# A change to a kernel

A Trainium2 kernel in Tile for eight cores. Each change is traced through the code before it is run; then its result is given, and at the end why.

## The inputs

From the reference program:

~~~python
kernel_name = 'mk_adaln_d1_jaxref_r4_9dfe2f'
~~~

The reference program's inputs, by name, type and shape, before any split over the cores:

~~~text
L0_attn_x: bfloat16 [4, 512, 512]
L0_attn_wq_down: bfloat16 [512, 192]
L0_attn_wq_up: bfloat16 [192, 2048]
L0_attn_wq_rope: bfloat16 [192, 1024]
L0_attn_wkv_down: bfloat16 [512, 128]
L0_attn_wk_up: bfloat16 [128, 2048]
L0_attn_wv_up: bfloat16 [128, 2048]
L0_attn_wk_rope: bfloat16 [512, 64]
L0_attn_wo: bfloat16 [2048, 512]
L0_ffn_router_w: bfloat16 [16, 512]
L0_ffn_w_gate: bfloat16 [16, 512, 352]
L0_ffn_w_up: bfloat16 [16, 512, 352]
L0_ffn_w_down: bfloat16 [16, 352, 512]
L0_ffn_sh_gate: bfloat16 [512, 1408]
L0_ffn_sh_up: bfloat16 [512, 1408]
L0_ffn_sh_down: bfloat16 [1408, 512]
L0_ffn_sh_gate_w: bfloat16 [512, 1]
L0_c: bfloat16 [4, 512]
L0_wmod: bfloat16 [512, 3072]
~~~

## The kernel

This version passes the check below.

~~~python
import numpy as np
import ml_dtypes
import concourse.bass as bass
import concourse.tile as tile
from concourse import mybir
from concourse.libnrt import CoreAddress, get_dma_mask_from_physical
from concourse.replica_groups import logical_to_physical_core_id
BF = mybir.dt.bfloat16
F32 = mybir.dt.float32
ACT = mybir.ActivationFunctionType
ALU = mybir.AluOpType
AX = mybir.AxisListType
NH, HD, RD, QR, KVR = 16, 128, 64, 192, 128
E, IM, ISH = 16, 352, 1408
EPS = 1e-5
ASCALE = 1.0 / float(np.sqrt(HD + RD))
def input_shard_spec():
    return {
        "L0_attn_x": (("core_a", "core_b"), None, None),
        "L0_c": (("core_a", "core_b"), None),
    }
def _slot_tiles(par):
    return [par, 1 - par, 3 - par, 2 + par]
def _tables():
    inv = 1.0 / 10000.0 ** (np.arange(0, RD, 2, dtype=np.float32) / RD)
    out = np.zeros((2, 128, 1792), np.float32)
    for par in range(2):
        tiles = _slot_tiles(par)
        pos = np.concatenate([np.arange(128) + 128 * t for t in tiles])
        fr = np.outer(inv, pos.astype(np.float32))
        out[par, :, 0:512] = np.tile(np.cos(fr), (4, 1))
        out[par, :, 512:1024] = np.tile(np.sin(fr), (4, 1))
        q0 = np.arange(128) + 128 * tiles[0]
        q1 = np.arange(128) + 128 * tiles[2]
        out[par, :, 1024:1280] = np.where(pos[None, :256] > q0[:, None], -1e30, 0.0)
        out[par, :, 1280:1792] = np.where(pos[None, :] > q1[:, None], -1e30, 0.0)
    return out.astype(ml_dtypes.bfloat16)
NCST = 610
def _consts():
    a = np.zeros((128, NCST), np.float32)
    a[:, 0:128] = np.eye(128)
    a[:, 128:256] = np.triu(np.ones((128, 128)))
    a[:, 256:384] = 1.0
    a[:, 384:480] = np.arange(96)[None, :]
    a[:, 480:482] = np.arange(128)[:, None] + np.array([0, 128])[None, :]
    a[:, 482:610] = 4.0 * (np.arange(128)[:, None] == np.arange(128)[None, :] % 16)
    return a.astype(ml_dtypes.bfloat16)
CAP = 96
UPW = 2848
NB = 10
def kernel(tc, ins, outs):
    nc = tc.nc
    PE = mybir.EngineType.PE
    x_d = ins["L0_attn_x"]
    out_d = outs[0]
    pid = nc.sync.partition_id()
    par = pid % 2
    cst_d = nc.inline_tensor(_consts(), name="cst_c")
    tab_d = nc.inline_tensor(_tables(), name="tab_c")
    def pool(name, bufs=1, side="left"):
        return tc.alloc_tile_pool(name=name, bufs=bufs, side=side)
    cp = pool("const")
    shp = pool("shw")
    srl = pool("shr")
    atp = pool("attn")
    rot = pool("rot", bufs=2)
    stp = pool("start", side="right")
    srot = pool("srot", bufs=2, side="right")
    mm = nc.tensor.matmul
    ps = tc.alloc_tile_pool(name="ps", bufs=1, space=bass.MemoryType.PSUM)
    TAGS = {"S0": 1, "S1": 1, "S2": 1, "S3": 1, "pt": 2, "pol": 1, "pso": 1}
    def bank(tag, name, shape=(128, 512), dt=F32):
        return ps.tile(list(shape), dt, name=name, tag=tag, bufs=TAGS[tag])
    turn = [0]
    def any_bank(shape, dt, name):
        turn[0] += 1
        return bank(("S0", "S1", "pt", "S2", "S3", "pt")[turn[0] % 6], name, shape, dt)
    cst = cp.tile([128, NCST], BF, name="cst")
    ident, triu, ones, iota = cst[:, 0:128], cst[:, 128:256], cst[:, 256:384], cst[:, 384:480]
    tokid, rep16 = cst[:, 480:482], cst[0:16, 482:610]
    c_sb = stp.tile([128, 4], BF, name="c_sb")
    x_sb = cp.tile([128, 4, 512], BF, name="x_sb")
    masks = atp.tile([128, 768], BF, name="masks")
    tabs = stp.tile([128, 1024], BF, name="tabs")
    wm = stp.tile([128, 4, 1024], BF, name="wm")
    wm2 = atp.tile([128, 4, 2048], BF, name="wm2")
    wmv = ins["L0_wmod"].rearrange("(p k) n -> p k n", k=4)
    nc.scalar.dma_start(c_sb[:], ins["L0_c"][0, :].rearrange("(p k) -> p k", k=4))
    nc.scalar.dma_start(wm[:, 0, :], wmv[:, 0, 0:1024])
    offs = [par * 128, (1 - par) * 128, (3 - par) * 128, (2 + par) * 128]
    for s in range(4):
        nc.sync.dma_start(x_sb[:, s, :], x_d[0, bass.ds(offs[s], 128), :])
    nc.sync.dma_start(cst[:], cst_d[:, :])
    nc.sync.dma_start(wm[:, 1:4, :], wmv[:, 1:4, 0:1024])
    wkvd = stp.tile([128, 4, 128], BF, name="wkvd")
    nc.sync.dma_start(wkvd[:], ins["L0_attn_wkv_down"].rearrange("(p k) n -> p k n", k=4))
    wkr = stp.tile([128, 4, 64], BF, name="wkr")
    nc.sync.dma_start(wkr[:], ins["L0_attn_wk_rope"].rearrange("(p k) n -> p k n", k=4))
    wqd0 = stp.tile([128, 4, 192], BF, name="wqd0")
    nc.sync.dma_start(wqd0[:], ins["L0_attn_wq_down"].rearrange("(p k) n -> p k n", k=4))
    wku = stp.tile([128, 2048], BF, name="wku")
    nc.sync.dma_start(wku[:], ins["L0_attn_wk_up"][:, :])
    wqu1 = stp.tile([128, 2048], BF, name="wqu1")
    wqu2 = stp.tile([128, 2048], BF, name="wqu2")
    def load_wqu(c):
        nc.sync.dma_start(wqu1[:, c], ins["L0_attn_wq_up"][0:128, c])
        nc.sync.dma_start(wqu2[0:64, c], ins["L0_attn_wq_up"][128:192, c])
        nc.sync.dma_start(wqu2[64:128, c], ins["L0_attn_wq_up"][128:192, c])
    load_wqu(slice(0, 512))
    nc.sync.dma_start(tabs[:], tab_d[bass.ds(par, 1), :, 0:1024].rearrange("o p n -> (o p) n"))
    wqr1 = stp.tile([128, 1024], BF, name="wqr1")
    wqr2 = stp.tile([128, 1024], BF, name="wqr2")
    nc.sync.dma_start(wqr1[:], ins["L0_attn_wq_rope"][0:128, :])
    nc.sync.dma_start(wqr2[0:64, :], ins["L0_attn_wq_rope"][128:192, :])
    nc.sync.dma_start(wqr2[64:128, :], ins["L0_attn_wq_rope"][128:192, :])
    nc.sync.dma_start(masks[:], tab_d[bass.ds(par, 1), :, 1024:1792].rearrange("o p n -> (o p) n"))
    load_wqu(slice(512, 2048))
    nc.sync.dma_start(wm2[:], wmv[:, :, 1024:3072])
    rw = cp.tile([16, 512], BF, name="rw")
    nc.sync.dma_start(rw[:], ins["L0_ffn_router_w"][:, :])
    tokf = cp.tile([128, 2], F32, name="tokf")
    nc.gpsimd.tensor_copy(tokf[:], tokid)
    sgw = cp.tile([128, 4], BF, name="sgw")
    nc.sync.dma_start(sgw[:], ins["L0_ffn_sh_gate_w"].rearrange("(p k) o -> p (k o)", k=4))
    wvu = atp.tile([128, 2048], BF, name="wvu")
    nc.sync.dma_start(wvu[:], ins["L0_attn_wv_up"][:, :])
    wo = atp.tile([128, 16, 512], BF, name="wo")
    nc.sync.dma_start(wo[:], ins["L0_attn_wo"].rearrange("(h p) n -> p h n", p=128))
    shg = shp.tile([128, 2 * UPW], BF, name="shg", tag="sh0", bufs=1)[:, 0:5632].rearrange("p (k n) -> p k n", k=4)
    shu = shp.tile([128, 2 * UPW], BF, name="shu", tag="sh1", bufs=1)[:, 0:5632].rearrange("p (k n) -> p k n", k=4)
    shd = shp.tile([128, 2 * UPW], BF, name="shd", tag="sh2", bufs=1)[:, 0:5632].rearrange("p (j n) -> p j n", j=11)
    nc.sync.dma_start(shg, ins["L0_ffn_sh_gate"].rearrange("(p k) n -> p k n", k=4))
    nc.sync.dma_start(shu, ins["L0_ffn_sh_up"].rearrange("(p k) n -> p k n", k=4))
    nc.sync.dma_start(shd, ins["L0_ffn_sh_down"].rearrange("(j p) n -> p j n", p=128))
    modT = cp.tile([128, 4, 4], F32, name="modT")
    ga_b = atp.tile([128, 512], F32, name="ga_b")
    gb_b = cp.tile([128, 512], F32, name="gb_b")
    x1 = cp.tile([128, 2, 512], F32, name="x1")
    h2n = cp.tile([128, 2, 512], BF, name="h2n")
    h2T = cp.tile([128, 256, 4], BF, name="h2T")
    st = cp.tile([128, 6, 6], F32, name="st")
    mv = cp.tile([128, 6, 2], F32, name="mv")
    rstd = cp.tile([128, 6], F32, name="rstd")
    mhalf = cp.tile([128, 4], F32, name="mhalf")
    nc.gpsimd.memset(mhalf[:], -0.5)
    warm = cp.tile([128, 1], F32, name="warm")
    nc.gpsimd.memset(warm[:], 1.0)
    nc.gpsimd.tensor_tensor(out=warm[:], in0=warm[:], in1=mhalf[:, 0:1], op=ALU.pow)
    ash = cp.tile([128, 11, 256], BF, name="ash")
    rwT = cp.tile([128, 4, 17], BF, name="rwT")
    scb = cp.tile([128, 4, 128], BF, name="scb")
    sc = cp.tile([128, 4], BF, name="sc")
    def ln_rstd(i0, n):
        r = rstd[:, i0:i0 + n]
        nc.gpsimd.tensor_scalar(out=r, in0=mv[:, i0:i0 + n, 1], scalar1=EPS, scalar2=1.0, op0=ALU.add, op1=ALU.mult)
        nc.gpsimd.tensor_tensor(out=r, in0=r, in1=mhalf[:, 0:n], op=ALU.pow)
    core_order = tc.manual_schedule(engines={PE, mybir.EngineType.DVE, mybir.EngineType.Activation, mybir.EngineType.Pool})
    core_order.__enter__()
    wup = stp.tile([128, 512], BF, name="wup")
    nc.vector.memset(wup[:], 0.0)
    pwu = bank("pt", "pwu")
    def keep_warm(n):
        for i in range(n):
            mm(pwu[:], wup[:, 0:128], wup[:], start=True, stop=True)
    keep_warm(25)
    scf = stp.tile([128, 4], F32, name="scf")
    xn = stp.tile([128, 4, 512], BF, name="xn")
    hT = stp.tile([128, 4, 512], BF, name="hT")
    epsc = stp.tile([128, 1], F32, name="epsc")
    nc.vector.memset(epsc[:], EPS)
    nc.scalar.activation(scf[:], c_sb[:], ACT.Exp, scale=-1.0)
    nc.vector.tensor_scalar(out=scf[:], in0=scf[:], scalar1=1.0, scalar2=None, op0=ALU.add)
    nc.vector.reciprocal(scf[:], scf[:])
    nc.vector.tensor_tensor(out=sc[:], in0=c_sb[:], in1=scf[:], op=ALU.mult)
    for s in range(4):
        nc.vector.bn_stats(st[:, s, :], x_sb[:, s, :])
        nc.vector.bn_aggr(mv[:, s, :], st[:, s, :])
    std = stp.tile([128, 4], F32, name="std")
    nc.scalar.activation(std[:], mv[:, 0:4, 1], ACT.Sqrt, bias=epsc[:, 0:1], scale=1.0)
    nc.scalar.activation(scf[:], scf[:], ACT.Exp)
    nc.vector.reciprocal(rstd[:, 0:4], std[:])
    for s in range(4):
        nc.vector.tensor_scalar(out=xn[:, s, :], in0=x_sb[:, s, :], scalar1=mv[:, s, 0:1], scalar2=rstd[:, s:s + 1], op0=ALU.subtract, op1=ALU.mult)
    xnv = xn[:].rearrange("p s (h f) -> p s f h", f=4)
    def mod_cols(w, first, tag="pol", later=False):
        psm = bank(tag, "psm", (128, 8))
        wk = w.rearrange("p k (m h f) -> p k m f h", m=2, f=4)
        for mi in range(2):
            for f in range(4):
                for k in range(4):
                    mm(psm[:, mi * 4 + f:mi * 4 + f + 1], wk[:, k, mi, f, :], sc[:, k:k + 1], start=(k == 0), stop=(k == 3))
        def put():
            nc.vector.tensor_copy(modT[:, first, :], psm[:, 0:4])
            nc.vector.tensor_scalar(out=modT[:, first + 1, :], in0=psm[:, 4:8], scalar1=1.0, scalar2=None, op0=ALU.add)
        return put if later else put()
    pst = [bank(f"S{f}", "pst", (128, 512), BF) for f in range(4)]
    for s in range(4):
        for f in range(4):
            nc.tensor.transpose(pst[f][:, s * 128:(s + 1) * 128], xnv[:, s, f, :], ident)
        if s == 1:
            mod_cols(wm[:], 0)
    keep_warm(4)
    for f in range(4):
        if f % 2 == 0:
            nc.vector.tensor_scalar(out=hT[:, f, :], in0=pst[f][:], scalar1=modT[:, 1, f:f + 1], scalar2=modT[:, 0, f:f + 1], op0=ALU.mult, op1=ALU.add)
        else:
            nc.scalar.activation(hT[:, f, :], pst[f][:], ACT.Identity, bias=modT[:, 0, f:f + 1], scale=modT[:, 1, f:f + 1])
    wkrA = stp.tile([128, 4, 2, 4, 32], BF, name="wkrA")
    wqd = stp.tile([128, 4, 128], BF, name="wqd")
    for j in range(2):
        nc.gpsimd.tensor_copy(wqd[:, :, j * 64:(j + 1) * 64], wqd0[:, :, 128:192])
    for j in range(4):
        nc.gpsimd.tensor_copy(wkrA[:, :, :, j, :], wkr[:].rearrange("p k (two d) -> p k two d", two=2))
    cosT = tabs[:, 0:512]
    sinT = tabs[:, 512:1024]
    csq = stp.tile([128, 2, 2, 256], BF, name="csq")
    for ab in range(2):
        nc.gpsimd.tensor_copy(csq[:, 0, ab, :].rearrange("p (s t) -> p s t", s=2), cosT.rearrange("p (s t) -> p s t", s=4)[:, 0::2, :])
        nc.gpsimd.tensor_copy(csq[:, 1, ab, :].rearrange("p (s t) -> p s t", s=2), sinT.rearrange("p (s t) -> p s t", s=4)[:, 0::2, :])
    w1v = stp.tile([128, 4, 2, 128], BF, name="w1v")
    w2v = stp.tile([128, 4, 128], BF, name="w2v")
    for ab in range(2):
        nc.gpsimd.tensor_copy(w1v[:, :, ab, :].rearrange("p g (j d) -> p g j d", d=32),
                              wqr1[:].rearrange("p (g j two d) -> p two g j d", g=4, j=4, two=2)[:, ab, :, :, :])
    for ab in range(2):
        r = slice(64 * ab, 64 * ab + 64)
        nc.gpsimd.tensor_copy(w2v[r, :, :].rearrange("p g (j d) -> p g j d", d=32),
                              wqr2[r, :].rearrange("p (g j two d) -> p two g j d", g=4, j=4, two=2)[:, ab, :, :, :])
    for k in range(4):
        nc.gpsimd.tensor_copy(scb[:, k, :], sc[:, k:k + 1].to_broadcast([128, 128]))
    kvT = atp.tile([128, 512], BF, name="kvT")
    psk = bank("pso", "psk")
    for f in range(4):
        mm(psk[:], wkvd[:, f, :], hT[:, f, :], start=(f == 0), stop=(f == 3))
    nc.scalar.copy(kvT[:], psk[:])
    ql1 = stp.tile([128, 256], BF, name="ql1")
    ql2 = stp.tile([128, 256], BF, name="ql2")
    hown = hT[:].rearrange("p f (s t) -> p f s t", s=4)
    psq = bank("pol", "psq")
    for f in range(4):
        mm(psq[:, 0:256], wqd0[:, f, 0:128], hown[:, f, 0::2, :], start=(f == 0), stop=(f == 3))
    for f in range(4):
        mm(psq[:, 256:512], wqd[:, f, :], hown[:, f, 0::2, :], start=(f == 0), stop=(f == 3))
    nc.scalar.copy(ql1[:], psq[:, 0:256])
    nc.vector.tensor_copy(ql2[:], psq[:, 256:512])
    kr = atp.tile([128, 2, 512], BF, name="kr")
    kps = []
    def k_rope(ab):
        p = bank(f"S{ab}", "psr")
        for f in range(4):
            mm(p[:], wkrA[:, f, ab, :, :].rearrange("p a b -> p (a b)"), hT[:, f, :], start=(f == 0), stop=(f == 3))
        kps.append(p)
    wkT = stp.tile([128, 16, 128], BF, name="wkT")
    def wk_trans(g):
        pw = bank("pt", "pw", (128, 512), BF)
        for j in range(4):
            h = 4 * g + j
            nc.tensor.transpose(pw[:, j * 128:(j + 1) * 128], wku[:, h * 128:(h + 1) * 128], ident)
        o = wkT[:, 4 * g:4 * g + 4, :].rearrange("p a b -> p (a b)")
        if g >= 2:
            nc.scalar.copy(o, pw[:])
        else:
            nc.vector.tensor_copy(o, pw[:])
    qr = atp.tile([128, 4, 2, 256], BF, name="qr")
    qabs = atp.tile([128, 16, 256], BF, name="qabs")
    def q_rope(gp, tags):
        pr = [bank(tags[ab], "pr") for ab in range(2)]
        for i in range(2):
            for ab in range(2):
                mm(pr[ab][:, i * 256:(i + 1) * 256], w1v[:, 2 * gp + i, ab, :], ql1[:], start=(i == 0), stop=False, skip_group_check=True)
        for i in range(2):
            for ab in range(2):
                r = slice(64 * ab, 64 * ab + 64)
                mm(pr[ab][:, i * 256:(i + 1) * 256], w2v[r, 2 * gp + i, :], ql2[r, :], start=False, stop=True, skip_group_check=True, tile_position=(64 * ab, 0))
        qraw[gp] = rope_raw(pr)
    qraw = {}
    def rope_raw(pr, raw=None, abs_=(0, 1)):
        if raw is None:
            raw = srot.tile([128, 2, 512], BF, name="raw", bufs=3)
        for ab in abs_:
            nc.scalar.copy(raw[:, ab, :], pr[ab][:])
        return raw
    def rope_mul(eng, raw, tq, tab, c, ab):
        n = c.stop - c.start
        for cs in range(2):
            eng.tensor_tensor(out=tq[:, 2 * ab + cs, 0:n], in0=raw[:, ab, c], in1=tab[cs][:, 0:n], op=ALU.mult)
    def rope_sum(eng, tq, o0, o1, n):
        eng.tensor_tensor(out=o0, in0=tq[:, 0, 0:n], in1=tq[:, 3, 0:n], op=ALU.subtract)
        eng.tensor_tensor(out=o1, in0=tq[:, 2, 0:n], in1=tq[:, 1, 0:n], op=ALU.add)
    bg = []
    def bg_run(n):
        for _ in range(min(n, len(bg))):
            bg.pop(0)()
    def q_turn_bg(g):
        c = slice(256 * (g % 2), 256 * (g % 2) + 256)
        raw = qraw[g // 2]
        tq = srot.tile([128, 4, 256], BF, name="tqq")
        for ab in range(2):
            for cs in range(2):
                bg.append(lambda ab=ab, cs=cs: nc.gpsimd.tensor_tensor(out=tq[:, 2 * ab + cs, :], in0=raw[:, ab, c], in1=csq[:, cs, 0, :], op=ALU.mult))
        bg.append(lambda: nc.gpsimd.tensor_tensor(out=qr[:, g, 0, :], in0=tq[:, 0, :], in1=tq[:, 3, :], op=ALU.subtract))
        bg.append(lambda: nc.gpsimd.tensor_tensor(out=qr[:, g, 1, :], in0=tq[:, 2, :], in1=tq[:, 1, :], op=ALU.add))
    def q_turn(g, eng):
        c = slice(256 * (g % 2), 256 * (g % 2) + 256)
        tq = srot.tile([128, 4, 256], BF, name="tqq")
        for ab in range(2):
            rope_mul(eng, qraw[g // 2], tq, [csq[:, cs, 0, :] for cs in range(2)], c, ab)
        rope_sum(eng, tq, qr[:, g, 0, :], qr[:, g, 1, :], 256)
    qcs = {}
    def q_content(g, tags):
        pq = [bank(tags[b], "pq") for b in range(2)]
        for j in range(4):
            h = 4 * g + j
            mm(pq[j % 2][:, (j // 2) * 256:(j // 2 + 1) * 256], wqu1[:, h * 128:(h + 1) * 128], ql1[:], start=(j < 2), stop=False, skip_group_check=True)
        for j in range(4):
            h = 4 * g + j
            r = slice(64 * (j % 2), 64 * (j % 2) + 64)
            mm(pq[j % 2][:, (j // 2) * 256:(j // 2 + 1) * 256], wqu2[r, h * 128:(h + 1) * 128], ql2[r, :], start=False, stop=True, skip_group_check=True, tile_position=(64 * (j % 2), 0))
        qc = srot.tile([128, 2, 512], BF, name="qc")
        nc.scalar.copy(qc[:, 0, :], pq[0][:])
        nc.vector.tensor_copy(qc[:, 1, :], pq[1][:])
        qcs[g] = qc
    def q_absorb(g, tags):
        for b in range(2):
            pq2 = bank(tags[b], "pq2")
            for i in range(2):
                mm(pq2[:, i * 256:(i + 1) * 256], wkT[:, 4 * g + 2 * i + b, :], qcs[g][:, b, i * 256:(i + 1) * 256], start=True, stop=True)
            o = qabs[:, 4 * g + b:4 * g + b + 3:2, :]
            i_ = pq2[:].rearrange("p (i t) -> p i t", i=2)
            if b == 0 or g < 2:
                nc.scalar.copy(o, i_)
            else:
                nc.vector.tensor_copy(o, i_)
    kvt = atp.tile([128, 4, 128], BF, name="kvt")
    def kv_trans():
        pst2 = bank("pt", "pst2", (128, 512), BF)
        for s in range(4):
            nc.tensor.transpose(pst2[:, s * 128:(s + 1) * 128], kvT[:, s * 128:(s + 1) * 128], ident)
        nc.vector.tensor_copy(kvt[:].rearrange("p a b -> p (a b)"), pst2[:])
    wk_trans(0)
    kv_trans()
    k_rope(0)
    kraw = rope_raw(kps, None, (0,))
    ktq = xn
    rope_mul(nc.vector, kraw, ktq, [cosT, sinT], slice(0, 512), 0)
    wk_trans(1)
    k_rope(1)
    rope_raw(kps, kraw, (1,))
    q_content(0, ("S2", "S3"))
    rope_mul(nc.vector, kraw, ktq, [cosT, sinT], slice(0, 512), 1)
    q_rope(0, ("S0", "S1"))
    rope_sum(nc.vector, ktq, kr[:, 0, :], kr[:, 1, :], 512)
    q_absorb(0, ("pol", "pso"))
    wk_trans(2)
    q_turn(0, nc.vector)
    q_content(1, ("S2", "S3"))
    wk_trans(3)
    ew = {}
    wd = {}
    late = {}
    def load_up(e, t, eng):
        eng.memset(t[:, 2816:2848], 0.0)
        nc.sync.dma_start(t[:, 0:1408].rearrange("p (k n) -> p k n", k=4), ins["L0_ffn_w_gate"][e].rearrange("(p k) n -> p k n", k=4))
        nc.sync.dma_start(t[:, 1408:2816].rearrange("p (k n) -> p k n", k=4), ins["L0_ffn_w_up"][e].rearrange("(p k) n -> p k n", k=4))
        ew[e] = t
    def load_down(e, t):
        v = t.rearrange("p (j n) -> p j n", j=3)
        nc.sync.dma_start(v[:, 0:2, :], ins["L0_ffn_w_down"][e, 0:256, :].rearrange("(j p) n -> p j n", p=128))
        nc.sync.dma_start(v[0:96, 2, :], ins["L0_ffn_w_down"][e, 256:352, :])
        wd[e] = v
    def start_experts():
        late["p"] = pool("expw", side="right")
        for e in range(NB):
            load_up(e, late["p"].tile([128, 2 * 1536], BF, name=f"ew{e}", tag=f"ew{e}", bufs=1)[:], nc.gpsimd)
    groups = [(1, 0), (0, 0), (1, 1), (1, 2), (1, 3), (0, 1), (0, 2), (0, 3)]
    LATE = 1
    NG = len(groups)
    T = {}
    WQ = {0: 256, 1: 512}
    def s_main(i, j):
        if i >= NG:
            return
        qt, g = groups[i]
        W = WQ[qt]
        T["S", i, j] = bank(f"S{j}", "S")
        mm(T["S", i, j][:, 0:W], qabs[:, 4 * g + j, qt * 128:(qt + 1) * 128], kvT[:, 0:W], start=True, stop=False)
    def s_rope(i):
        if i >= NG:
            return
        qt, g = groups[i]
        W = WQ[qt]
        for ab in range(2):
            for j in range(4):
                r = slice(32 * j, 32 * j + 32)
                mm(T["S", i, j][:, 0:W], qr[r, g, ab, qt * 128:(qt + 1) * 128], kr[r, ab, 0:W], start=False, stop=(ab == 1), tile_position=(32 * j, 0))
        T["P", i] = []
        T["D", i] = []
        T["n", i] = rot.tile([128, 4], F32, name="nmax", bufs=3)
        T["r", i] = rot.tile([128, 4], F32, name="rs", bufs=3)
        T["rr", i] = rot.tile([128, 4], F32, name="rr", bufs=3)
    def row_max(i, j):
        qt, g = groups[i]
        W = WQ[qt]
        mask = masks[:, 0:256] if qt == 0 else masks[:, 256:768]
        T["sm", i, j] = rot.tile([128, 512], F32, name="sm", bufs=3)
        nc.vector.tensor_tensor_reduce(out=T["sm", i, j][:, 0:W], in0=T["S", i, j][:, 0:W], in1=mask, scale=-ASCALE, scalar=1e30, op0=ALU.add, op1=ALU.min, accum_out=T["n", i][:, j:j + 1])
    def row_exp(i, j):
        W = WQ[groups[i][0]]
        pr_ = rot.tile([128, 512], BF, name="pr_", bufs=7)
        nc.scalar.activation(pr_[:, 0:W], T["sm", i, j][:, 0:W], ACT.Exp, bias=T["n", i][:, j:j + 1], scale=-1.0, accum_out=T["r", i][:, j:j + 1])
        T["P", i].append(pr_)
    def row_diag(i, j):
        rr = T["rr", i]
        nc.vector.reciprocal(rr[:, j:j + 1], T["r", i][:, j:j + 1])
        dg = rot.tile([128, 128], BF, name="dg", bufs=7)
        nc.gpsimd.tensor_scalar(out=dg[:], in0=ident, scalar1=rr[:, j:j + 1], scalar2=1.0, op0=ALU.mult, op1=ALU.mult)
        T["D", i].append(dg)
        bg_run(2 if j == 2 else 1)
    def p_trans(i, j):
        if not 0 <= i < NG:
            return
        qt, g = groups[i]
        W = WQ[qt]
        nk = W // 128
        if j == 0:
            T["PT", i] = rot.tile([128, 4, 4, 128], BF, name="PT")
        pt = bank("pt", "pt")
        for t in range(nk):
            mm(pt[:, t * 128:(t + 1) * 128], T["P", i][j][:, t * 128:(t + 1) * 128], T["D", i][j][:], start=True, stop=True)
        eng = nc.scalar.copy if j == 2 else nc.vector.tensor_copy
        eng(T["PT", i][:, 0:nk, j, :], pt[:, 0:W].rearrange("p (t q) -> p t q", q=128))
    def av(i):
        qt, g = groups[i]
        nk = WQ[qt] // 128
        pol = bank("pol", "pol")
        for t in range(nk):
            mm(pol[:], kvt[:, t, :], T["PT", i][:, t, :, :].rearrange("p a b -> p (a b)"), start=(t == 0), stop=(t == nk - 1))
        T["pol", i] = pol
    def av_out(i):
        ol = rot.tile([128, 512], BF, name="ol")
        nc.scalar.copy(ol[:], T["pol", i][:])
        T["ol", i] = ol
    def vup(i):
        qt, g = groups[i]
        poh = bank("pol", "poh")
        for j in range(4):
            mm(poh[:, j * 128:(j + 1) * 128], wvu[:, (4 * g + j) * 128:(4 * g + j + 1) * 128], T["ol", i][:, j * 128:(j + 1) * 128], start=True, stop=True)
        oh = ash[:, 9:11, :].rearrange("p a b -> p (a b)") if i == LATE else rot.tile([128, 512], BF, name="oh")[:]
        nc.scalar.copy(oh, poh[:])
        T["oh", i] = oh
    def wout(i, j, late=False):
        if not 0 <= i < NG or (i == LATE and not late):
            return
        qt, g = groups[i]
        if g == 0 and j == 0:
            T["pso"] = bank("pso", "pso")
        mm(T["pso"][:], T["oh", i][:, j * 128:(j + 1) * 128], wo[:, 4 * g + j, :], start=(g == 0 and j == 0), stop=(g == 3 and j == 3))
        if g == 3 and j == 3:
            t1 = rot.tile([128, 512], F32, name="sgn", bufs=1)
            nc.vector.tensor_tensor(out=t1[:], in0=T["pso"][:], in1=ga_b[:], op=ALU.mult)
            T["t1", qt] = t1
    def residual(qt):
        nc.vector.tensor_tensor(out=x1[:, qt, :], in0=T["t1", qt][:], in1=x_sb[:, 2 * qt, :], op=ALU.add)
        nc.vector.bn_stats(st[:, 4 + qt, :], x1[:, qt, :])
        nc.vector.bn_aggr(mv[:, 4 + qt, :], st[:, 4 + qt, :])
        ln_rstd(4 + qt, 1)
    def ln_out(qt):
        nc.vector.tensor_scalar(out=h2n[:, qt, :], in0=x1[:, qt, :], scalar1=mv[:, 4 + qt, 0:1], scalar2=rstd[:, 4 + qt:5 + qt], op0=ALU.subtract, op1=ALU.mult)
    h2v = h2n[:].rearrange("p s (h f) -> p s f h", f=4)
    def h2_trans(s, tags):
        for h in range(2):
            pst = bank(tags[h], "pst3", (128, 2, 128), BF)
            for f in range(2):
                nc.tensor.transpose(pst[:, f, :], h2v[:, s, 2 * h + f, :], ident)
            for f in range(2):
                k = 2 * h + f
                o = h2T[:, s * 128:(s + 1) * 128, k]
                if h == 0:
                    nc.vector.tensor_scalar(out=o, in0=pst[:, f, :], scalar1=modT[:, 3, k:k + 1], scalar2=modT[:, 2, k:k + 1], op0=ALU.mult, op1=ALU.add)
                else:
                    nc.scalar.activation(o, pst[:, f, :], ACT.Identity, bias=modT[:, 2, k:k + 1], scale=modT[:, 3, k:k + 1])
    def gate_raw(off, gt):
        psg = bank("pt", "psg")
        for k in range(4):
            mm(psg[:], scb[:, k, :], wm2[:, k, off:off + 512], start=(k == 0), stop=(k == 3))
        return lambda: nc.scalar.mul(gt[:], psg[:], 2.0)
    def gate_fix(gt, tmp):
        nc.scalar.activation(tmp[:], gt[:], ACT.Abs)
        nc.vector.tensor_scalar(out=gt[:], in0=gt[:], scalar1=0.0, scalar2=0.5, op0=ALU.is_ge, op1=ALU.subtract)
        nc.vector.scalar_tensor_tensor(out=gt[:], in0=tmp[:], scalar=0.5, in1=gt[:], op0=ALU.max, op1=ALU.mult)
    def mod2():
        put = mod_cols(wm2[:, :, 512:1536], 2, "pt", True)
        prw = bank("pt", "prw", (128, 4, 16), BF)
        for f in range(4):
            nc.tensor.transpose(prw[:, f, :], rw[:].rearrange("e (h f) -> e f h", f=4)[:, f, :], ident[0:16, 0:16])
        def out():
            put()
            nc.vector.tensor_copy(rwT[:, :, 0:16], prw[:])
            nc.vector.tensor_copy(rwT[:, :, 16:17], sgw[:].rearrange("p (k o) -> p k o", o=1))
        return out
    def shared_up(s, j):
        pg = any_bank([128, 2, 128], F32, "pgs")
        for w, W in enumerate((shg, shu)):
            for f in range(4):
                mm(pg[:, w, :], W[:, f, j * 128:(j + 1) * 128], h2T[:, s * 128:(s + 1) * 128, f], start=(f == 0), stop=(f == 3))
        sl = srl.tile([128, 128], BF, name="sls", bufs=3)
        nc.scalar.activation(sl[:], pg[:, 0, :], ACT.Silu)
        nc.vector.tensor_tensor(out=ash[:, j, s * 128:(s + 1) * 128], in0=pg[:, 1, :], in1=sl[:], op=ALU.mult)
    for j in range(4):
        s_main(0, j)
    q_absorb(1, ("pol", "pso"))
    s_rope(0)
    q_rope(1, ("pol", "pso"))
    for i in range(NG):
        mid = 2 <= i
        row_max(i, 0)
        row_exp(i, 0)
        if i > 0:
            row_diag(i - 1, 3)
        p_trans(i - 1, 0)
        row_max(i, 1)
        p_trans(i - 1, 1)
        if mid:
            av(i - 2)
            av_out(i - 2)
        if i == 1:
            q_absorb(2, ("pol", "pso"))
        s_main(i + 1, 0)
        row_exp(i, 1)
        p_trans(i - 1, 2)
        s_main(i + 1, 1)
        if i == 2:
            q_absorb(3, ("pso", "pt"))
        row_max(i, 2)
        row_exp(i, 2)
        if i == 0:
            mod2()()
            q_content(2, ("pol", "pso"))
            gates = [gate_raw(0, ga_b)]
        wout(i - 3, 0)
        row_max(i, 3)
        row_diag(i, 0)
        wout(i - 3, 1)
        p_trans(i - 1, 3)
        s_main(i + 1, 2)
        if i == 0:
            gates.append(gate_raw(1536, gb_b))
        if mid:
            vup(i - 2)
        row_diag(i, 1)
        if i == 1:
            q_content(3, ("pol", "pso"))
        wout(i - 3, 2)
        wout(i - 3, 3)
        row_exp(i, 3)
        if i == 0:
            for g in gates:
                g()
        s_main(i + 1, 3)
        s_rope(i + 1)
        row_diag(i, 2)
        if i == 0:
            q_turn(1, nc.vector)
        if i < 2:
            q_turn_bg(2 + i)
        if i == 3:
            bg_run(99)
            srot.release()
            stp.release()
            start_experts()
        if i == 5:
            gate_fix(ga_b, rot.tile([128, 512], F32, name="sgn", bufs=1))
    row_diag(7, 3)
    residual(1)
    ln_out(1)
    core_order.__exit__(None, None, None)
    pe_order = tc.manual_schedule(engines={PE, mybir.EngineType.Pool})
    pe_order.__enter__()
    av(6)
    av_out(6)
    p_trans(7, 0)
    p_trans(7, 1)
    for j in range(4):
        wout(LATE, j, True)
    p_trans(7, 2)
    p_trans(7, 3)
    wout(5, 0)
    wout(5, 1)
    vup(6)
    wout(5, 2)
    wout(5, 3)
    h2_trans(1, ("S0", "S1"))
    av(7)
    av_out(7)
    for j in range(4):
        wout(6, j)
    shared_up(1, 0)
    vup(7)
    shared_up(1, 1)
    for j in range(4):
        wout(7, j)
    residual(0)
    ln_out(0)
    shared_up(1, 2)
    rot.release()
    atp.release()
    fp = pool("ffn")
    fr = pool("ffnr", bufs=2)
    for e in range(0, 9, 3):
        t = fp.tile([128, 3 * 1536], BF, name=f"wd{e}")
        for q in range(3):
            load_down(e + q, t[:, 1536 * q:1536 * (q + 1)])
    lg = fp.tile([128, 2, 17], F32, name="lg")
    m8 = fp.tile([128, 2, 8], F32, name="m8")
    dl = fp.tile([128, 2, 16], F32, name="dl")
    ex = fp.tile([128, 2, 16], F32, name="ex")
    exs = fp.tile([128, 2], F32, name="exs")
    mk = fp.tile([128, 2, 16], BF, name="mk")
    pm = fp.tile([128, 2, 16], F32, name="pm")
    s4 = fp.tile([128, 2], F32, name="s4")
    comb = fp.tile([128, 2, 16], BF, name="comb")
    sg = fp.tile([128, 2], F32, name="sg")
    posm = fp.tile([128, 2, 16], BF, name="posm")
    most = fp.tile([128, 1], mybir.dt.int32, name="most")
    posi = fp.tile([128, 3, 2, 16], mybir.dt.int32, name="posi")
    lo = fp.tile([128, 2, 16, 16], BF, name="lo")
    hi = fp.tile([128, 2, 16, 6], BF, name="hi")
    ix16 = fp.tile([16, 96], BF, name="ix16")
    ix = fp.tile([128, 96], mybir.dt.uint16, name="ix")
    hs = fp.tile([128, 16, 96, 4], BF, name="hs", tag="big", bufs=1)
    Sw = fp.tile([128, 2, 3, 16, 32], BF, name="Sw")
    def route_logits():
        plg = any_bank([128, 2, 17], F32, "plg")
        for s in range(2):
            for f in range(4):
                mm(plg[:, s, :], h2T[:, s * 128:(s + 1) * 128, f], rwT[:, f, :], start=(f == 0), stop=(f == 3))
        nc.vector.tensor_copy(lg[:], plg[:])
        for s in range(2):
            nc.vector.max(m8[:, s, :], lg[:, s, 0:16])
        nc.vector.tensor_tensor(out=mk[:], in0=lg[:, :, 0:16], in1=m8[:, :, 3:4].to_broadcast([128, 2, 16]), op=ALU.is_ge)
        nc.vector.tensor_tensor(out=dl[:], in0=lg[:, :, 0:16], in1=m8[:, :, 0:1].to_broadcast([128, 2, 16]), op=ALU.subtract)
        nc.scalar.activation(dl[:], dl[:], ACT.Tanh, scale=0.5)
    def route_pos():
        pcs = any_bank([128, 2, 16], F32, "pcs")
        mm(pcs[:, 0, :], triu, mk[:, 0, :], start=True, stop=True)
        mm(pcs[:, 1, :], ones, mk[:, 0, :], start=True, stop=False)
        mm(pcs[:, 1, :], triu, mk[:, 1, :], start=False, stop=True)
        nc.vector.tensor_tensor(out=posm[:], in0=pcs[:], in1=mk[:], op=ALU.mult)
        nc.vector.tensor_scalar(out=posi[:, 0, :, :], in0=posm[:], scalar1=-1.0, scalar2=None, op0=ALU.add)
        nc.vector.tensor_scalar(out=posi[:, 1, :, :], in0=posi[:, 0, :, :], scalar1=15, scalar2=None, op0=ALU.bitwise_and)
        nc.vector.tensor_scalar(out=posi[:, 2, :, :], in0=posi[:, 0, :, :], scalar1=4, scalar2=None, op0=ALU.arith_shift_right)
        for o, n, k in ((hi, 6, 2), (lo, 16, 1)):
            io = iota[:, 0:n].rearrange("p (a b r) -> p a b r", a=1, b=1).to_broadcast([128, 2, 16, n])
            pw = posi[:, k, :, :].rearrange("p s (e q) -> p s e q", q=1).to_broadcast([128, 2, 16, n])
            nc.vector.tensor_tensor(out=o[:], in0=io, in1=pw, op=ALU.is_equal)
        for s in range(2):
            nc.vector.tensor_scalar(out=hi[:, s, :, :], in0=hi[:, s, :, :], scalar1=tokf[:, s:s + 1], scalar2=None, op0=ALU.mult)
        nc.vector.tensor_scalar(out=posm[:], in0=posm[:], scalar1=-1.0, scalar2=None, op0=ALU.add)
        nc.vector.reduce_max(most[:], pcs[:, 1, :], axis=AX.X)
    def route_index(part):
        if part == 0:
            pix = any_bank([16, 96], F32, "pix")
            for e in range(E):
                for s in range(2):
                    mm(pix[:, 6 * e:6 * e + 6], lo[:, s, e, :], hi[:, s, e, :], start=(s == 0), stop=(s == 1))
            nc.vector.tensor_copy(ix16[:], pix[:])
        else:
            pix = any_bank([128, 96], F32, "pix2")
            mm(pix[:], rep16, ix16[:], start=True, stop=True)
            nc.vector.tensor_copy(ix[:], pix[:])
    def gather(e):
        nc.gpsimd.indirect_copy(hs[:, e:e + 2, :, :].rearrange("p e r f -> p (e r) f"), h2T[:], ix[:, 6 * e:6 * e + 12], True)
    def route_weights():
        nc.vector.tensor_scalar(out=ex[:], in0=dl[:], scalar1=-1.0, scalar2=1.0, op0=ALU.mult, op1=ALU.add)
        nc.vector.reciprocal(ex[:], ex[:])
        nc.vector.scalar_tensor_tensor(out=ex[:], in0=dl[:], scalar=1.0, in1=ex[:], op0=ALU.add, op1=ALU.mult)
        nc.vector.tensor_tensor(out=pm[:], in0=ex[:], in1=mk[:], op=ALU.mult)
        nc.vector.reduce_sum(exs[:], ex[:], axis=AX.X)
        nc.vector.reduce_sum(s4[:], pm[:], axis=AX.X)
        nc.vector.scalar_tensor_tensor(out=s4[:], in0=exs[:], scalar=1e-9, in1=s4[:], op0=ALU.mult, op1=ALU.max)
        nc.vector.reciprocal(s4[:], s4[:])
        nc.vector.tensor_tensor(out=comb[:], in0=pm[:], in1=s4[:].rearrange("p (s o) -> p s o", o=1).to_broadcast([128, 2, 16]), op=ALU.mult)
        nc.scalar.activation(sg[:], lg[:, :, 16], ACT.Tanh, scale=0.5)
        nc.vector.tensor_scalar(out=sg[:], in0=sg[:], scalar1=1.0, scalar2=0.5, op0=ALU.add, op1=ALU.mult)
    def one_hot(s, i):
        io = iota[:, 32 * i:32 * i + 32].rearrange("p (o r) -> p o r", o=1).to_broadcast([128, 16, 32])
        pw = posm[:, s, :].rearrange("p (e q) -> p e q", q=1).to_broadcast([128, 16, 32])
        cw = comb[:, s, :].rearrange("p (e q) -> p e q", q=1).to_broadcast([128, 16, 32])
        S = fr.tile([128, 16, 32], BF, name="S")
        nc.vector.tensor_tensor(out=S[:], in0=io, in1=pw, op=ALU.is_equal)
        nc.vector.tensor_tensor(out=Sw[:, s, i, :, :], in0=S[:], in1=cw, op=ALU.mult)
    acc = fp.tile([128, 2, 512], F32, name="acc")
    def shared_down(s):
        py = bank(("pol", "pso")[s], "py")
        for j in range(11):
            mm(py[:], ash[:, j, s * 128:(s + 1) * 128], shd[:, j, :], start=(j == 0), stop=(j == 10))
        return py
    def shared_out(s, py):
        nc.vector.scalar_tensor_tensor(out=acc[:, s, :], in0=py[:], scalar=sg[:, s:s + 1], in1=gb_b[:], op0=ALU.mult, op1=ALU.mult)
        nc.vector.tensor_tensor(out=acc[:, s, :], in0=acc[:, s, :], in1=x1[:, s, :], op=ALU.add)
    gate_fix(gb_b, fp.tile([128, 512], F32, name="gtmp"))
    for j in range(3, 11):
        shared_up(1, j)
    py1 = shared_down(1)
    h2_trans(0, ("pt", "pt"))
    route_logits()
    for j in range(11):
        shared_up(0, j)
        if j == 1:
            route_pos()
        if j == 6:
            route_index(0)
        if j == 9:
            route_index(1)
            for e in range(0, E, 2):
                gather(e)
            route_weights()
    for k in range(2):
        t = shp.tile([128, 2 * UPW], BF, name=f"up{k}", tag=f"sh{k}", bufs=1)
        for q in range(2):
            load_up(NB + 2 * k + q, t[:, UPW * q:UPW * (q + 1)], nc.vector)
    py0 = shared_down(0)
    t = shp.tile([128, 2 * UPW], BF, name="up2", tag="sh2", bufs=1)
    for q in range(2):
        load_up(NB + 4 + q, t[:, UPW * q:UPW * (q + 1)], nc.vector)
    shared_out(1, py1)
    shared_out(0, py0)
    STt = fp.tile([128, 12, 2, 128], BF, name="STt")
    def slot_trans(i):
        pstw = any_bank([128, 4, 2, 128], BF, "pstw")
        for qd in range(4):
            for s in range(2):
                nc.tensor.transpose(pstw[:, qd, s, :], Sw[:, s, i, 4 * qd:4 * qd + 4, :].rearrange("p a b -> p (a b)"), ident)
        if i == 1:
            nc.scalar.copy(STt[:, i::3, :, :], pstw[:])
        else:
            nc.vector.tensor_copy(STt[:, i::3, :, :], pstw[:])
    ae = {}
    def overflow():
        ov = fp.tile([128, 8192], BF, name="ov", tag="big", bufs=1)
        ovw = ov[:, 0:2816]
        ovd = ov[:, 2816:4352].rearrange("p (j n) -> p j n", j=3)
        ova = ov[:, 4352:5120].rearrange("p (j n) -> p j n", j=3)
        ovs = ov[:, 5120:5376]
        ovy = fr.tile([128, 512], F32, name="ovy", bufs=1)
        ovc = fr.tile([128, 2, 16], F32, name="ovc", bufs=1)
        with tc.If(n_most > CAP):
            nc.vector.scalar_tensor_tensor(out=ovc[:], in0=posm[:], scalar=CAP - 0.5, in1=comb[:], op0=ALU.is_gt, op1=ALU.mult)
            with tc.For_i(0, E) as e:
                nc.scalar.dma_start(ovw[:, 0:1408].rearrange("p (k n) -> p k n", k=4), ins["L0_ffn_w_gate"][bass.ds(e, 1)].rearrange("o (p k) n -> p (o k) n", k=4))
                nc.scalar.dma_start(ovw[:, 1408:2816].rearrange("p (k n) -> p k n", k=4), ins["L0_ffn_w_up"][bass.ds(e, 1)].rearrange("o (p k) n -> p (o k) n", k=4))
                nc.scalar.dma_start(ovd[:, 0:2, :], ins["L0_ffn_w_down"][bass.ds(e, 1), 0:256, :].rearrange("o (j p) n -> p (o j) n", p=128))
                nc.scalar.dma_start(ovd[0:96, 2, :], ins["L0_ffn_w_down"][bass.ds(e, 1), 256:352, :].rearrange("o p n -> (o p) n"))
                for j in range(3):
                    m = 128 if j < 2 else 96
                    pgu = bank("pol", "pgu", (128, 2, 256))
                    for w in range(2):
                        for f in range(4):
                            c = 1408 * w + f * IM + j * 128
                            mm(pgu[0:m, w, :], ovw[:, c:c + m], h2T[:, :, f], start=(f == 0), stop=(f == 3))
                    nc.scalar.activation(ovs[0:m, :], pgu[0:m, 0, :], ACT.Silu)
                    nc.vector.tensor_tensor(out=ova[0:m, j, :], in0=pgu[0:m, 1, :], in1=ovs[0:m, :], op=ALU.mult)
                for s in range(2):
                    pd = bank("pso", "pd")
                    for j in range(3):
                        k = 128 if j < 2 else 96
                        mm(pd[:], ova[0:k, j, s * 128:(s + 1) * 128], ovd[0:k, j, :], start=(j == 0), stop=(j == 2))
                    nc.vector.scalar_tensor_tensor(out=ovy[:], in0=pd[:], scalar=ovc[:, s, bass.ds(e, 1)], in1=gb_b[:], op0=ALU.mult, op1=ALU.mult)
                    nc.vector.tensor_tensor(out=acc[:, s, :], in0=acc[:, s, :], in1=ovy[:], op=ALU.add)
    def expert_up(e):
        pg = any_bank([128, 3, 96], F32, "pg")
        pu = any_bank([128, 3, 96], F32, "pu")
        for p_, o in ((pg, 0), (pu, 1408)):
            for j in range(3):
                for f in range(4):
                    c = o + f * IM + j * 128
                    mm(p_[:, j, :], ew[e][:, c:c + 128], hs[:, e, :, f], start=(f == 0), stop=(f == 3))
        sl = fr.tile([128, 3, 96], BF, name="sle", bufs=3)
        nc.scalar.activation(sl[:], pg[:], ACT.Silu)
        a = fp.tile([128, 3, 96], BF, name=f"ae{e}")
        nc.vector.tensor_tensor(out=a[:], in0=pu[:], in1=sl[:], op=ALU.mult)
        ae[e] = a
    for e in range(E):
        expert_up(e)
        if e < 4:
            t = late["p"].tile([128, 2 * 1536], BF, name=f"wdx{e}", tag=f"ew{e}", bufs=1)
            for q in range(2):
                if 9 + 2 * e + q < E:
                    load_down(9 + 2 * e + q, t[:, 1536 * q:1536 * (q + 1)])
        if 2 <= e < 8:
            one_hot((e - 2) % 2, (e - 2) // 2)
        if e in (6, 8, 10):
            slot_trans((e - 6) // 2)
    n_most = nc.values_load(most[127:128, 0:1], engines=mybir.ALL_ENGINES, min_val=0, max_val=256)
    overflow()
    every = fp.tile([128, 8, 2, 2, 256], BF, name="every", tag="big", bufs=1)
    for c in range(2):
        for r in range(1, 8):
            nc.gpsimd.memset(every[:, r, c, :, :], 0.0)
    pacc = [bank(("pol", "pso")[s], f"pacc{s}", (128, 2, 256)) for s in range(2)]
    tiles = [(qd, i) for qd in range(4) for i in range(3)]
    ys = {}
    def down(c, n):
        py = any_bank([128, 2, 256], F32, "pyq")
        for u in range(2):
            qd, i = tiles[2 * n + u]
            for j in range(3):
                k = 128 if j < 2 else 96
                for q in range(4):
                    e = 4 * qd + q
                    mm(py[32 * q:32 * q + 32, u, :], ae[e][0:k, j, 32 * i:32 * i + 32], wd[e][0:k, j, c * 256:(c + 1) * 256], start=(j == 0), stop=(j == 2), tile_position=(0, 32 * q))
        y = fr.tile([128, 2, 256], BF, name="y", bufs=8)
        for u in range(2):
            nc.vector.tensor_tensor(out=y[:, u, :], in0=py[:, u, :], in1=gb_b[:, c * 256:(c + 1) * 256], op=ALU.mult)
        ys[n] = y
    def scatter(c, n, s):
        for u in range(2):
            mm(pacc[s][:, c, :], STt[:, 2 * n + u, s, :], ys[n][:, u, :], start=(n == 0 and u == 0), stop=(n == 5 and u == 1))
    def finish(c, s):
        nc.vector.tensor_tensor(out=every[:, 0, c, s, :], in0=pacc[s][:, c, :], in1=acc[:, s, c * 256:(c + 1) * 256], op=ALU.add)
    def send(c, ss, sem):
        w = every[:, :, c, ss, :]
        for arm in tc.SwitchCoreId([mybir.EngineType.Pool], n=128):
            r = arm.logical % 8
            to, ca = peer(arm.logical - r, arm.node_id_4)
            if r != 0:
                cc.remote_dma(w[:, r], w[:, 0], remote_sem=sem, pid=ca.pnc, routing_id=ca.rid,
                              dma_engine_mask=get_dma_mask_from_physical(int(arm) % 128, to))
            else:
                n_in = 0
                for r2 in range(1, 8):
                    fr2 = logical_to_physical_core_id(arm.logical + r2, arm.node_id_4)
                    n_in += bin(get_dma_mask_from_physical(fr2, to)).count("1")
                cc.wait_inc(sem, n_in, acquire=[w[:, 1:8]])
    def store(c, s):
        for pr2 in range(2):
            t = _slot_tiles(pr2)[2 * s]
            eng = nc.sync if pr2 == 0 else nc.scalar
            eng.dma_start(out_d[:, t * 128:(t + 1) * 128, c * 256:(c + 1) * 256].rearrange("b p n -> p b n"), every[:, pr2::2, c, s, :])
    def peer(k, node):
        phys = logical_to_physical_core_id(k, node)
        return phys, CoreAddress.from_physical(phys)
    with tc.collective(replica_groups=[list(range(8))], shared_outs=[every[:]], sems=3) as cc:
        cc.wait_entry_barrier(synchronizes=[every[:, 1:8, :, :, :]])
        for n in range(3):
            down(0, n)
        for n in range(3, 6):
            down(0, n)
        for n in range(6):
            for s in range(2):
                scatter(0, n, s)
        for n in range(3):
            down(1, n)
        for s in range(2):
            finish(0, s)
        send(0, slice(0, 2), cc.sems[0])
        for n in range(3, 6):
            down(1, n)
        for s in range(2):
            for n in range(6):
                scatter(1, n, s)
            finish(1, s)
            send(1, slice(s, s + 1), cc.sems[1 + s])
            if s == 0:
                for s2 in range(2):
                    store(0, s2)
            store(1, s)
    pe_order.__exit__(None, None, None)
    ps.release()
    fr.release()
    fp.release()
    late["p"].release()
    srl.release()
    shp.release()
    cp.release()
~~~

## The check

Each version is built for the chip and then run in the instruction-level simulator with its race detector on. The run must end, and the outputs must be finite and agree with the reference within bounds. A version can fail by a data race, a semaphore race, a deadlock, NaN or inf, wrong values, a read of memory that it has not written, or a refusal by the build. The simulator fills memory that was never written with NaN and refuses most reads of bytes that still belong to an earlier tile. Tile gives a tile its slot at its first write; tiles of one tag take their slots in the order in which the code first writes them, while other ready work may be reordered; a deadlock over slots is found when the kernel is built. The race detector takes semaphore waits and drains, with what follows from them, as order. Queue order serves between TensorE's matmuls and transposes, except in the row-tile case below; on another engine it does not order a compute instruction's write after an earlier compute instruction's read, whatever the distance. It also counts as data races, when nothing orders them, two engines on one PSUM bank and 32-partition quadrant, reads included; two matmuls from different row tiles of one tiling mode into one bank and quadrant; and two Pool instructions in which different Q7 cores both read or both write the same 16 partitions, the cores being counted from each operand's start partition. A wait on an engine's compute instruction covers its earlier compute instructions. Most reads of SBUF or PSUM bytes last written under another tensor's name are refused, padding included.

## Change 1, to the kernel above

~~~diff
--- before.py
+++ after.py
@@ -484,9 +484,10 @@
         for k in range(4):
             mm(psg[:], scb[:, k, :], wm2[:, k, off:off + 512], start=(k == 0), stop=(k == 3))
         return lambda: nc.scalar.mul(gt[:], psg[:], 2.0)
-    def gate_fix(gt, tmp):
+    def gate_sign(gt, tmp):
         nc.scalar.activation(tmp[:], gt[:], ACT.Abs)
         nc.vector.tensor_scalar(out=gt[:], in0=gt[:], scalar1=0.0, scalar2=0.5, op0=ALU.is_ge, op1=ALU.subtract)
+    def gate_mul(gt, tmp):
         nc.vector.scalar_tensor_tensor(out=gt[:], in0=tmp[:], scalar=0.5, in1=gt[:], op0=ALU.max, op1=ALU.mult)
     def mod2():
         put = mod_cols(wm2[:, :, 512:1536], 2, "pt", True)
@@ -539,6 +540,11 @@
             gates = [gate_raw(0, ga_b)]
         wout(i - 3, 0)
         row_max(i, 3)
+        if i == 5:
+            gtmp = rot.tile([128, 512], F32, name="sgn", bufs=1)
+            gate_sign(ga_b, gtmp)
+        if i == 6:
+            gate_mul(ga_b, gtmp)
         row_diag(i, 0)
         wout(i - 3, 1)
         p_trans(i - 1, 3)
@@ -568,8 +574,6 @@
             srot.release()
             stp.release()
             start_experts()
-        if i == 5:
-            gate_fix(ga_b, rot.tile([128, 512], F32, name="sgn", bufs=1))
     row_diag(7, 3)
     residual(1)
     ln_out(1)
@@ -622,6 +626,7 @@
     sg = fp.tile([128, 2], F32, name="sg")
     posm = fp.tile([128, 2, 16], BF, name="posm")
     most = fp.tile([128, 1], mybir.dt.int32, name="most")
+    cnt = fp.tile([128, 16], mybir.dt.int32, name="cnt")
     posi = fp.tile([128, 3, 2, 16], mybir.dt.int32, name="posi")
     lo = fp.tile([128, 2, 16, 16], BF, name="lo")
     hi = fp.tile([128, 2, 16, 6], BF, name="hi")
@@ -657,6 +662,7 @@
             nc.vector.tensor_scalar(out=hi[:, s, :, :], in0=hi[:, s, :, :], scalar1=tokf[:, s:s + 1], scalar2=None, op0=ALU.mult)
         nc.vector.tensor_scalar(out=posm[:], in0=posm[:], scalar1=-1.0, scalar2=None, op0=ALU.add)
         nc.vector.reduce_max(most[:], pcs[:, 1, :], axis=AX.X)
+        nc.vector.tensor_scalar(out=cnt[:], in0=pcs[:, 1, :], scalar1=1.0, scalar2=float(CAP), op0=ALU.max, op1=ALU.min)
     def route_index(part):
         if part == 0:
             pix = any_bank([16, 96], F32, "pix")
@@ -668,6 +674,17 @@
             pix = any_bank([128, 96], F32, "pix2")
             mm(pix[:], rep16, ix16[:], start=True, stop=True)
             nc.vector.tensor_copy(ix[:], pix[:])
+    sin_, sout = {}, {}
+    def route_shapes():
+        _, n = nc.values_load_multi_w_load_instructions(cnt[127:128, :], engines=[PE], min_val=1, max_val=CAP,
+                                                        skip_runtime_bounds_check_because="clamped to 1..CAP by the vector engine")
+        four, one = nc.tensor.to_reg(4), nc.tensor.to_reg(1)
+        rest = [(one, one)] * 3
+        for e in range(0, E, 2):
+            regs = [nc.tensor.shape_register(2 * e + k) for k in range(4)]
+            nc.tensor.move_shape(regs, [[(four, n[e])] + rest, [(one, n[e])] + rest, [(four, n[e + 1])] + rest, [(one, n[e + 1])] + rest])
+            for k in range(2):
+                sin_[e + k], sout[e + k] = regs[2 * k], regs[2 * k + 1]
     def gather(e):
         nc.gpsimd.indirect_copy(hs[:, e:e + 2, :, :].rearrange("p e r f -> p (e r) f"), h2T[:], ix[:, 6 * e:6 * e + 12], True)
     def route_weights():
@@ -698,7 +715,9 @@
     def shared_out(s, py):
         nc.vector.scalar_tensor_tensor(out=acc[:, s, :], in0=py[:], scalar=sg[:, s:s + 1], in1=gb_b[:], op0=ALU.mult, op1=ALU.mult)
         nc.vector.tensor_tensor(out=acc[:, s, :], in0=acc[:, s, :], in1=x1[:, s, :], op=ALU.add)
-    gate_fix(gb_b, fp.tile([128, 512], F32, name="gtmp"))
+    gtmp = fp.tile([128, 512], F32, name="gtmp")
+    gate_sign(gb_b, gtmp)
+    gate_mul(gb_b, gtmp)
     for j in range(3, 11):
         shared_up(1, j)
     py1 = shared_down(1)
@@ -719,6 +738,7 @@
         t = shp.tile([128, 2 * UPW], BF, name=f"up{k}", tag=f"sh{k}", bufs=1)
         for q in range(2):
             load_up(NB + 2 * k + q, t[:, UPW * q:UPW * (q + 1)], nc.vector)
+    route_shapes()
     py0 = shared_down(0)
     t = shp.tile([128, 2 * UPW], BF, name="up2", tag="sh2", bufs=1)
     for q in range(2):
@@ -774,7 +794,7 @@
             for j in range(3):
                 for f in range(4):
                     c = o + f * IM + j * 128
-                    mm(p_[:, j, :], ew[e][:, c:c + 128], hs[:, e, :, f], start=(f == 0), stop=(f == 3))
+                    mm(p_[:, j, :].shape_from_register(sout[e]), ew[e][:, c:c + 128], hs[:, e, :, f].shape_from_register(sin_[e]), start=(f == 0), stop=(f == 3))
         sl = fr.tile([128, 3, 96], BF, name="sle", bufs=3)
         nc.scalar.activation(sl[:], pg[:], ACT.Silu)
         a = fp.tile([128, 3, 96], BF, name=f"ae{e}")
~~~

### Trace

**1. Hunks in order.**
- `gate_fix` is split into `gate_sign` (Abs to `tmp`, sign to `gt`) and `gate_mul` (final product into `gt`).
- In the attention loop, `gate_sign(ga_b, gtmp)` runs at i=5 and `gate_mul` at i=6, both after `row_max(i, 3)`. The tile is `rot` tag "sgn", bufs=1.
- The old call at the end of trip 5 is removed.
- `cnt` [128,16] int32 is added to pool `fp` (64 bytes per partition).
- A VectorE `tensor_scalar` writes `cnt` from `pcs[:, 1, :]`, with max 1 and min 96.
- `route_shapes` loads row 127 of `cnt` into TensorE registers and fills shape registers 0..31.
- The `gb_b` gate makes both calls in sequence.
- `route_shapes()` is called before `py0 = shared_down(0)`.
- In `expert_up`, the matmul output and moving operand take their shapes from `sout[e]` and `sin_[e]`. This touches `pg`, `pu` and `hs`.

**2. Gate split on `ga_b`.** Does anything use "sgn" or `ga_b` between i=5 and i=6? The other "sgn" user is `t1` in `wout`, made when g==3 and j==3. `groups[4]` is (1,3), so the first `t1` comes from `wout(i - 3, 3)` at i=7. `gate_mul` at i=6 precedes it, so the single slot is free, and `ga_b` is final when `t1` multiplies by it. At i=5, `wout(2, ..)` has g=1; at i=6, `wout(3, ..)` has g=2; neither makes a `t1`. The order within the gate is still Abs, sign, max-and-multiply, each linked through `gt` and `tmp`, which Tile tracks. This is closed by `if g == 3 and j == 3:`.

**3. Gate on `gb_b`.** `gtmp = fp.tile(...)` is written by Abs and then read by `gate_mul`. These are the same three instructions in the same order as before. The name `gtmp` is rebound at Python level after the first tile's last use at i=6.

**4. `cnt`.** Does row 127 hold the totals? `pcs[:, 1, :]` is `ones`ᵀ·mk[:,0] plus `triu`ᵀ·mk[:,1], an inclusive prefix count. At partition 127 it is the number of this core's 256 tokens that chose each expert. The clamp leaves 1..96. VectorE may read PSUM and write an int32 SBUF tile, as `reduce_max(most[:], pcs[:, 1, :])` does one line earlier. Both are on VectorE, so they make no two-engine bank conflict, and they write different tiles. The load reads `cnt[127:128, :]`, written under that name.

**5. Shape registers.** For e=0 the indices are 0..3; for e=14 they are 28..31. `sin_[0]` is (4, n0) and `sout[0]` is (1, n0). For `hs[:, e, :, f]` from `hs` [128,16,96,4], the slot step is 4 elements, which matches `four`. For `p_[:, j, :]` the step is 1. For e+1, `regs[2]` is (4, n1) and `regs[3]` is (1, n1), and k=1 selects exactly those. The last read is slot 95 at most, since n ≤ 96, so there is no out-of-range access. TensorE alone uses these registers, in the order PE is given. Register-file capacity and the body of `move_shape` are not shown, and the Trainium skill does not say how many shape registers exist.

**6. What the matmuls now write.** Before, each of the 3 × 4 matmuls per half filled `p_[:, j, 0:96]`. Now `mm(p_[:, j, :].shape_from_register(sout[e]), ...)` fills columns 0..n_e−1 of each block j. The readers are unchanged: `nc.scalar.activation(sl[:], pg[:], ACT.Silu)` reads all 3 × 96 columns, and `tensor_tensor(out=a[:], in0=pu[:], in1=sl[:], op=ALU.mult)` does likewise for `pu`. Who writes columns n_e..95?
- No memset or other instruction writes to `pg` or `pu`.
- The first matmul's `start` clears has_written bits over the bank but no data. The Trainium skill's PSUM page says bytes of the region that the matmul does not write keep their old data.

**7. Is n_e below 96 in practice?** Every token selects its top four: `mk` is logits ≥ `m8[:, :, 3:4]`. Without ties, 256 tokens × 4 = 1024 selections over 16 experts, an average of 64. At least one expert therefore has n ≤ 64, on every core and for any inputs without such ties. For such an expert, columns 64..95 at least of each of the three blocks are left unwritten by this tile.

**8. What the leftover bytes are.** Count `any_bank` calls. `shared_up(1, *)` makes 11 and `plg` is call 12; `shared_up(0,0)` and `(0,1)` are 13 and 14, `pcs` is 15, j=2..6 are 16..20 and `pix` is 21; j=7..9 are 22..24, `pix2` is 25 and j=10 is 26. Expert 0's `pg` is call 27, and 27 % 6 = 3 gives S2; `pu` is call 28, S3. Calls 21, 15 and 9 were also on S2:
- `pix` covered partitions 0..15, columns 0..95;
- `pcs` covered 128 partitions, columns 0..31;
- `pgs` (call 9) covered columns 0..255;
- columns 256..287 last came from the attention tile `S`.

With n_0 = 64, `pg[:, 0, 64:96]` therefore holds `pix` data on partitions 0..15 and `pgs` data elsewhere. These bytes belong to earlier tiles, and the Silu reads them.

**9. Could it be harmless?** Numerically it mostly would be. The leftovers are finite, and `STt` is zero for slots beyond an expert's count, since no token has that position. So the finite extra columns of `ae` would add nothing to the output. The check nevertheless refuses most reads of bytes last written under another tensor's name, padding included. The readers take static full-width shapes, so this reasoning does not save them.

**10. Remaining places.** `a[:]` is written in full, so `down` adds no new unwritten read in SBUF. The overflow path does not use the shape registers. `route_shapes` adds TensorE waits on `cnt` only, and `cnt` depends on work issued earlier on PE, so no cycle appears.

**11. Weighing.** The gate split and the counts hold up. One fault is certain from the counts: for an expert with fewer than 96 tokens, Silu on ScalarE (and then the VectorE product) reads PSUM columns that its own tile never received. The first is likely in expert 0, otherwise in a later one. The forecast is a refused read of another tile's leftover bytes. The main uncertainty is the builder's unseen handling of register shapes.

Verdict before the run: it reads memory that it has not written, or goes out of bounds (chance of passing: 13 in 100).

### Result

The version read memory that it had not written, or went out of bounds.

~~~text
concourse.bass_interp.WorkerFailure: Worker process crashed during simulation: 1 (exit code 1), 2 (exit code 1), 3 (exit code 1), 4 (exit code 1), 5 (exit code 1), 6 (exit code 1), 7 (exit code 1), 8 (exit code 1)
Worker 1 raised RuntimeError: Attempt to read data for psum tensor pg_1868 (id: 154) accessed memory that's potentially conflicting with
- S_870 (line 73, id: 74)
- pgs_1509 (line 73, id: 132)
- pix_1681 (line 73, 
~~~

## Trying a fix

Steps 6 and 8 found this fault: reading `pg_1868` (id 154) meets bytes of `S_870`, `pgs_1509` and `pix_1681`, after which the message is cut. Both full-width readers need defined columns in `pg` and `pu`; zeroing both also keeps `ae` complete for `down`.

~~~diff
--- before.py
+++ after.py
@@ -791,4 +791,6 @@
         pg = any_bank([128, 3, 96], F32, "pg")
         pu = any_bank([128, 3, 96], F32, "pu")
+        nc.vector.memset(pg[:], 0.0)
+        nc.vector.memset(pu[:], 0.0)
         for p_, o in ((pg, 0), (pu, 1408)):
             for j in range(3):
~~~

Each memset writes all 3 × 96 columns under its own tile's name, and `start` clears bits but no data, so Silu and the product read either sums or zeros. The tile's first write moves to VectorE, which adds slot waits but no new slot or space. The remaining risk is how Tile tracks operands shaped by registers, or a later fault there that the refused read hid. The memsets probably suffice. Chance of passing: 80 in 100.

The patched version passed the check.

The pass confirms that the refusal is gone and that the build accepts the added writes. The patch cures the fault: each tail now holds zeros of its own tile, while every matmul keeps its runtime width. It also adds an order: TensorE's matmuls into each tile wait for VectorE's memset of it. Whether the leftovers would have changed a number stays untested, and the patched version was not run on a chip.

## Why change 1 failed

The check's own rule decides the case: most reads of bytes last written under another tensor's name are refused, and the Silu's read here is one of them. Before the change, static 96-column matmuls wrote every column that the Silu and the product read.

By the code only the checker objects: the leftovers are earlier finite results, and `STt` is zero for slots past an expert's count. A chip was not run.

The trace in hindsight. Steps 6 to 8 decided it: the unwritten tails, the average of 64 and the bank's earlier owners. The call counts hold on a recount.

Step 5 left shape-register capacity and the body of `move_shape` open, being unprinted; the runs settle that the build accepts this use, and the pass that the values agree with the reference. Step 10's claim that the wait on `cnt` closes no cycle holds too. Step 9's harmless leftovers were not tested, since the patched version puts zeros in their place. The trace named no second fault, and the passing run showed none.

To carry over. When a matmul's output shape becomes a runtime count, compare it with the static extent that ScalarE and VectorE later read from that PSUM tile. Any tail that they still read needs an earlier write under the same tile, even where zero weights discard its value.
